# A change to a kernel

A Trainium2 kernel in Tile for eight cores. Each change is traced through the code before it is run; then its result is given, and at the end why.

## The reference

~~~python
import numpy as np
import jax
import jax.numpy as jnp
def _softmax(x, axis=-1):
    return jax.nn.softmax(x, axis=axis)
def _gelu(x):
    return jax.nn.gelu(x, approximate=True)
def _silu(x):
    return jax.nn.silu(x)
def _sigmoid(x):
    return jax.nn.sigmoid(x)
def _layernorm(x, axis=-1, eps=1e-05):
    m = jnp.mean(x, axis=axis, keepdims=True)
    v = jnp.var(x, axis=axis, keepdims=True)
    return (x - m) / jnp.sqrt(v + eps)
def _scatter_add(tgt, idx, src, axis=0):
    return tgt.at[idx].add(src)
def _segment_sum(src, seg, n):
    return jax.ops.segment_sum(src, seg, n)
kernel_name = 'mk_seq_postln_d1_jaxref_r8_5776bb'
def setup_float32(seed: int=0):
    np.random.seed(seed)
    _w = jnp.asarray
    def _L0_attn_setup():
        import jax, jax.numpy as jnp
        import numpy as np
        EMBED_DIM = 128
        VALUE_DIM = 256
        NUM_HEADS = 8
        KEY_DIM = EMBED_DIM // NUM_HEADS
        HEAD_DIM = VALUE_DIM // NUM_HEADS
        EPS = 1e-05
        B, S = (2, 256)
        def _xavier(k, shape, gain):
            a = gain * np.sqrt(6.0 / (shape[0] + shape[1]))
            return jax.random.uniform(k, shape, jnp.float32, -a, a)
        def _rel_pos(slen):
            lin = jnp.linspace(0.0, 1.0, KEY_DIM // 2)
            angle = jnp.repeat(1.0 / 10000.0 ** lin, 2)
            decay = jnp.log1p(-2.0 ** (-5.0 - jnp.arange(NUM_HEADS, dtype=jnp.float32)))
            idx = jnp.arange(slen, dtype=jnp.float32)
            sin = jnp.sin(idx[:, None] * angle[None, :])
            cos = jnp.cos(idx[:, None] * angle[None, :])
            diff = idx[:, None] - idx[None, :]
            m = jnp.where(diff[None] >= 0, jnp.exp(diff[None] * decay[:, None, None]), 0.0)
            m = m / jnp.sqrt(m.sum(-1, keepdims=True))
            return (sin, cos, m)
        def _rotate_every_two(x):
            x1 = x[..., ::2]
            x2 = x[..., 1::2]
            return jnp.stack((-x2, x1), axis=-1).reshape(x.shape)
        key = jax.random.key(0)
        ks = jax.random.split(key, 6)
        g = 2.0 ** (-2.5)
        return {'x': jax.random.normal(ks[0], (B, S, EMBED_DIM), jnp.float32), 'wq': _xavier(ks[1], (EMBED_DIM, EMBED_DIM), g), 'wk': _xavier(ks[2], (EMBED_DIM, EMBED_DIM), g), 'wv': _xavier(ks[3], (EMBED_DIM, VALUE_DIM), g), 'wg': _xavier(ks[4], (EMBED_DIM, VALUE_DIM), g), 'wo': _xavier(ks[5], (VALUE_DIM, EMBED_DIM), 1.0)}
    _L0_attn_in = _L0_attn_setup()
    def _L0_ffn_setup():
        import jax, jax.numpy as jnp
        import numpy as np
        E = 8
        H = 128
        F = 128
        K = 2
        B, T = (2, 128)
        key = jax.random.key(0)
        k1, k2, k3, k4 = jax.random.split(key, 4)
        return {'hidden_states': jax.random.normal(k1, (B, T, H), dtype=jnp.float32), 'router_weight': jax.random.normal(k2, (E, H), dtype=jnp.float32), 'gate_up_proj': jax.random.normal(k3, (E, 2 * F, H), dtype=jnp.float32), 'down_proj': jax.random.normal(k4, (E, H, F), dtype=jnp.float32)}
    _L0_ffn_in = _L0_ffn_setup()
    _d = {'L0_attn_x': _L0_attn_in['x'], 'L0_attn_wq': _L0_attn_in['wq'], 'L0_attn_wk': _L0_attn_in['wk'], 'L0_attn_wv': _L0_attn_in['wv'], 'L0_attn_wg': _L0_attn_in['wg'], 'L0_attn_wo': _L0_attn_in['wo'], 'L0_ffn_router_weight': _L0_ffn_in['router_weight'], 'L0_ffn_gate_up_proj': _L0_ffn_in['gate_up_proj'], 'L0_ffn_down_proj': _L0_ffn_in['down_proj']}
    _x0 = _d['L0_attn_x']
    _d['L0_attn_x'] = jax.random.normal(jax.random.fold_in(jax.random.key(0), 1), (8, 1024, 128), dtype=_x0.dtype)
    del _x0
    return _d
def reference_float32(L0_attn_x, L0_attn_wq, L0_attn_wk, L0_attn_wv, L0_attn_wg, L0_attn_wo, L0_ffn_router_weight, L0_ffn_gate_up_proj, L0_ffn_down_proj):
    def _L0_attn_ref(x, wq, wk, wv, wg, wo):
        import jax, jax.numpy as jnp
        import numpy as np
        EMBED_DIM = 128
        VALUE_DIM = 256
        NUM_HEADS = 8
        KEY_DIM = EMBED_DIM // NUM_HEADS
        HEAD_DIM = VALUE_DIM // NUM_HEADS
        EPS = 1e-05
        B, S = (2, 256)
        def _xavier(k, shape, gain):
            a = gain * np.sqrt(6.0 / (shape[0] + shape[1]))
            return jax.random.uniform(k, shape, jnp.float32, -a, a)
        def _rel_pos(slen):
            lin = jnp.linspace(0.0, 1.0, KEY_DIM // 2)
            angle = jnp.repeat(1.0 / 10000.0 ** lin, 2)
            decay = jnp.log1p(-2.0 ** (-5.0 - jnp.arange(NUM_HEADS, dtype=jnp.float32)))
            idx = jnp.arange(slen, dtype=jnp.float32)
            sin = jnp.sin(idx[:, None] * angle[None, :])
            cos = jnp.cos(idx[:, None] * angle[None, :])
            diff = idx[:, None] - idx[None, :]
            m = jnp.where(diff[None] >= 0, jnp.exp(diff[None] * decay[:, None, None]), 0.0)
            m = m / jnp.sqrt(m.sum(-1, keepdims=True))
            return (sin, cos, m)
        def _rotate_every_two(x):
            x1 = x[..., ::2]
            x2 = x[..., 1::2]
            return jnp.stack((-x2, x1), axis=-1).reshape(x.shape)
        b, s, _ = x.shape
        sin, cos, mask = _rel_pos(s)
        q = x @ wq
        k = x @ wk * KEY_DIM ** (-0.5)
        v = x @ wv
        g = x @ wg
        q = q.reshape(b, s, NUM_HEADS, KEY_DIM).transpose(0, 2, 1, 3)
        k = k.reshape(b, s, NUM_HEADS, KEY_DIM).transpose(0, 2, 1, 3)
        qr = q * cos + _rotate_every_two(q) * sin
        kr = k * cos + _rotate_every_two(k) * sin
        vr = v.reshape(b, s, NUM_HEADS, HEAD_DIM).transpose(0, 2, 1, 3)
        qk = jnp.einsum('bhik,bhjk->bhij', qr, kr) * mask[None]
        denom = jnp.clip(jnp.abs(jax.lax.stop_gradient(qk).sum(-1, keepdims=True)), 1.0, None)
        qk = qk / denom
        out = jnp.einsum('bhij,bhjd->bihd', qk, vr)
        out = out * jax.lax.rsqrt(jnp.mean(out * out, axis=-1, keepdims=True) + EPS)
        out = out.reshape(b, s, VALUE_DIM)
        out = jax.nn.silu(g) * out
        return out @ wo
    def _L0_ffn_ref(hidden_states, router_weight, gate_up_proj, down_proj):
        import jax, jax.numpy as jnp
        import numpy as np
        E = 8
        H = 128
        F = 128
        K = 2
        B, T = (2, 128)
        b, t, h_dim = hidden_states.shape
        h = hidden_states.reshape(-1, h_dim)
        logits = h @ router_weight.T
        probs = jax.nn.softmax(logits, axis=-1)
        top_v, top_i = jax.lax.top_k(probs, K)
        top_v = top_v / top_v.sum(axis=-1, keepdims=True)
        combine = (jax.nn.one_hot(top_i, E, dtype=top_v.dtype) * top_v[..., None]).sum(axis=1)
        combine = combine.T
        def body(acc, xs):
            gu, dp, w = xs
            gate, up = jnp.split(h @ gu.T, 2, axis=-1)
            out = jax.nn.silu(gate) * up @ dp.T
            return (acc + w[:, None] * out, None)
        acc0 = jnp.zeros_like(h)
        final, _ = jax.lax.scan(body, acc0, (gate_up_proj, down_proj, combine))
        return final.reshape(b, t, h_dim)
    x = L0_attn_x
    x = _layernorm(x + _L0_attn_ref(x, L0_attn_wq, L0_attn_wk, L0_attn_wv, L0_attn_wg, L0_attn_wo), axis=-1)
    x = _layernorm(x + _L0_ffn_ref(x, L0_ffn_router_weight, L0_ffn_gate_up_proj, L0_ffn_down_proj), axis=-1)
    return x
_drawn_inputs = setup_float32
def setup_float32(seed=0):
    import zlib
    import numpy as np
    out = dict(_drawn_inputs(seed))
    spreads = {}
    factors = {}
    for name, (base, spread) in spreads.items():
        noise = np.random.default_rng([zlib.crc32(name.encode()), seed]).standard_normal(out[name].shape)
        drawn = base * np.exp(spread * noise) if base else spread * noise
        out[name] = jnp.asarray(drawn.astype(out[name].dtype))
    for name, factor in factors.items():
        out[name] = (out[name] * factor).astype(out[name].dtype)
    return out
def setup_inputs():
    return {k: jnp.asarray(v).astype(jnp.bfloat16) for k, v in setup_float32(0).items()}
def reference(**inputs):
    out = reference_float32(**{k: v.astype(jnp.float32) for k, v in inputs.items()})
    return jax.tree.map(lambda v: v.astype(jnp.bfloat16), out)
~~~

## The kernel

This version passes the check below.

~~~python
import ml_dtypes
import numpy as np
from concourse import bass, mybir
A = mybir.AluOpType
F = mybir.ActivationFunctionType
AX = mybir.AxisListType
bf = mybir.dt.bfloat16
f32 = mybir.dt.float32
i32 = mybir.dt.int32
u32 = mybir.dt.uint32
S, D, NH, KD, HD = 1024, 128, 8, 16, 32
NC_, G, GT = 8, 4, 256
EPS = 1e-5
def input_shard_spec():
    return {"L0_attn_x": (("core_a", "core_b", "hbm"), None, None)}
def _tables():
    lin = np.linspace(0.0, 1.0, KD // 2, dtype=np.float32)
    ang = np.repeat((1.0 / np.float32(10000.0) ** lin).astype(np.float32), 2).astype(np.float64)
    pos = np.arange(S, dtype=np.float64)
    ld = np.log1p(-(2.0 ** (-5.0 - np.arange(NH, dtype=np.float64))))
    cos, sin = np.cos(pos[:, None] * ang), np.sin(pos[:, None] * ang)
    sgn = np.where(np.arange(KD) % 2 == 0, -1.0, 1.0)
    norm = np.cumsum(np.exp(pos[:, None] * ld[None, :]), axis=0)
    qs = np.exp((pos[:, None] - S / 2) * ld) / np.sqrt(norm)
    ks = np.exp(-(pos[:, None] - S / 2) * ld) * KD**-0.5
    q = np.stack([cos[:, None, :] * qs[:, :, None], (sin * sgn)[:, None, :] * qs[:, :, None]], axis=2)
    q = q.reshape(S, 2, 128).transpose(2, 1, 0)
    k = np.stack([cos[:, None, :] * ks[:, :, None], (sin * sgn)[:, None, :] * ks[:, :, None]], axis=1)
    k = k.reshape(NC_, 128, 256).transpose(1, 0, 2)
    b = ml_dtypes.bfloat16
    return np.ascontiguousarray(q).astype(b), np.ascontiguousarray(k).astype(b)
def _consts():
    b = ml_dtypes.bfloat16
    eye = np.eye(128)
    tri = (np.arange(128)[:, None] <= np.arange(128)[None, :]).astype(np.float64)
    cen = eye - 1.0 / 128
    blk = (np.arange(128)[:, None] // 32 == np.arange(4)[None, :]).astype(np.float64)
    ones = np.ones((128, 1))
    return np.concatenate([eye, tri, cen, blk, blk / 32, ones], axis=1).astype(b)
def _sel():
    s = np.zeros((8, 2, 128))
    for h in range(8):
        s[h, h // 4, (h % 4) * 32 : (h % 4) * 32 + 32] = 1
    return s.astype(ml_dtypes.bfloat16)
def kernel(tc, ins, outs):
    nc = tc.nc
    V, SC, P, T = nc.vector, nc.scalar, nc.gpsimd, nc.tensor
    x, out = ins["L0_attn_x"], outs[0]
    qnp, knp = _tables()
    qtab_d = nc.inline_tensor(qnp, name="qtab_c")
    ktab_d = nc.inline_tensor(knp, name="ktab_c")
    const_d = nc.inline_tensor(_consts(), name="misc_c")
    sel_d = nc.inline_tensor(_sel(), name="sel_c")
    iota_d = nc.inline_tensor(np.tile(np.arange(8, dtype=np.float32), (128, 1)), name="iota_c")
    with (
        tc.sbuf_pool(name="one", bufs=1) as one,
        tc.sbuf_pool(name="two", bufs=2) as two,
        tc.tile_pool(name="dr", bufs=1, space=bass.MemoryType.DRAM) as dr,
        tc.psum_pool(name="pst", bufs=1) as pst,
        tc.psum_pool(name="pa", bufs=2) as pa,
        tc.psum_pool(name="pc", bufs=2) as pc,
        tc.psum_pool(name="pq", bufs=3) as pq_,
    ):
        def ba(shape, dt, name):
            return pa.tile(shape, dt, name=name, tag="a")
        def bc(shape, dt, name):
            return pc.tile(shape, dt, name=name, tag="c")
        def bs(shape, dt, name):
            return pq_.tile(shape, dt, name=name, tag="s")
        xs = one.tile([128, NC_, 128], bf, name="xs")
        cst = one.tile([128, 393], bf, name="cst")
        sel = one.tile([8, 2, 128], bf, name="sel")
        W = one.tile([128, 512], bf, name="W")
        wg = one.tile([128, 2, 128], bf, name="wg")
        wq = one.tile([128, 128], bf, name="wq")
        qtab = one.tile([128, 2, S], bf, name="qtab")
        ktab = one.tile([128, NC_, 256], bf, name="ktab")
        gu = one.tile([128, 16, 128], bf, name="gu")
        dn = one.tile([128, 8, 128], bf, name="dn")
        wo = one.tile([128, 2, 128], bf, name="wo")
        rw = one.tile([8, 128], bf, name="rw")
        iota = one.tile([128, 8], f32, name="iota")
        xv = x[0].rearrange("(c p) d -> p c d", p=128)
        nc.sync.dma_start(out=xs[:, 0:4], in_=xv[:, 0:4])
        nc.scalar.dma_start(out=cst[:], in_=const_d[:])
        nc.scalar.dma_start(out=W[:, 0:128], in_=ins["L0_attn_wk"][:])
        nc.sync.dma_start(out=W[:, 256:512], in_=ins["L0_attn_wv"][:])
        nc.scalar.dma_start(out=wq[:], in_=ins["L0_attn_wq"][:])
        nc.sync.dma_start(out=ktab[:, 0:4], in_=ktab_d[:, 0:4])
        nc.sync.dma_start(out=qtab[:, :, 0:512], in_=qtab_d[:, :, 0:512])
        nc.sync.dma_start(out=wg[:].rearrange("p k d -> p (k d)"), in_=ins["L0_attn_wg"][:])
        nc.sync.dma_start(out=xs[:, 4:8], in_=xv[:, 4:8])
        nc.sync.dma_start(out=ktab[:, 4:8], in_=ktab_d[:, 4:8])
        nc.sync.dma_start(out=qtab[:, :, 512:1024], in_=qtab_d[:, :, 512:1024])
        nc.sync.dma_start(out=wo[:], in_=ins["L0_attn_wo"].rearrange("(k p) d -> p k d", p=128))
        nc.sync.dma_start(out=rw[:], in_=ins["L0_ffn_router_weight"][:])
        nc.sync.dma_start(out=sel[:], in_=sel_d[:])
        nc.sync.dma_start(out=iota[:], in_=iota_d[:])
        nc.sync.dma_start(out=gu[:], in_=ins["L0_ffn_gate_up_proj"].rearrange("e (u f) h -> f (e u) h", u=2))
        nc.sync.dma_start(out=dn[:], in_=ins["L0_ffn_down_proj"].rearrange("e h f -> h e f"))
        ident, tri, cen = cst[:, 0:128], cst[:, 128:256], cst[:, 256:384]
        blk4, blkm, ones = cst[:, 384:388], cst[:, 388:392], cst[:, 392:393]
        zero = one.tile([128, 512], bf, name="zero")
        V.memset(zero[:], 0.0)
        v = one.tile([128, NC_, NH, 33], bf, name="v")
        V.memset(v[:, :, :, 32:33], 1.0)
        mhalf = one.tile([128, 2], f32, name="mhalf")
        V.memset(mhalf[:], -0.5)
        Wq2 = one.tile([128, 2, 4, 2, KD], bf, name="Wq2")
        wk2 = W[:, 0:256].rearrange("p (s m two) -> p s m two", s=2, two=2)
        P.tensor_copy(wk2[:, 1, :, 0], wk2[:, 0, :, 1])
        P.tensor_copy(wk2[:, 1, :, 1], wk2[:, 0, :, 0])
        wqv = wq[:].rearrange("p (t h d) -> p t h d", t=2, h=4)
        wqs = wq[:].rearrange("p (t h m two) -> p t h m two", t=2, h=4, two=2)
        for t in range(2):
            P.tensor_copy(Wq2[:, t, :, 0], wqv[:, t])
            w2v = Wq2[:, t, :, 1].rearrange("p h (m two) -> p h m two", two=2)
            P.tensor_copy(w2v[:, :, :, 0], wqs[:, t, :, :, 1])
            P.tensor_copy(w2v[:, :, :, 1], wqs[:, t, :, :, 0])
        xT = one.tile([128, S], bf, name="xT")
        def make_xT(hf):
            p_ = ba([128, 512], bf, "p_xT")
            for c in range(4):
                T.transpose(p_[:, c * 128 : c * 128 + 128], xs[:, hf * 4 + c], ident)
            V.tensor_copy(xT[:, hf * 512 : hf * 512 + 512], p_[:])
        wo_c = one.tile([128, 2, 136], bf, name="wo_c")
        wr_lo = one.tile([128, 2, 8], bf, name="wr_lo")
        cx = one.tile([128, 136], bf, name="cx")
        rw_lo = one.tile([128, 8], bf, name="rw_lo")
        def prep_router():
            V.tensor_copy(cx[:, 0:128], cen)
            p_ = bc([128, 8], bf, "p_rw")
            T.transpose(p_[:], rw[:], ident[0:8, 0:8])
            rwT = one.tile([128, 8], bf, name="rwT")
            V.tensor_copy(rwT[:], p_[:])
            p2 = bc([128, 8], f32, "p_rwc")
            T.matmul(p2[:], lhsT=cen, rhs=rwT[:], start=True, stop=True)
            V.tensor_copy(cx[:, 128:136], p2[:])
            V.tensor_tensor(rw_lo[:], p2[:], cx[:, 128:136], A.subtract)
            pw = bc([128, 2, 128], bf, "p_woT")
            for k in range(2):
                T.transpose(pw[:, k], wo[:, k], ident)
            woT = one.tile([128, 2, 128], bf, name="woT")
            V.tensor_copy(woT[:], pw[:])
            pr = bc([128, 2, 136], f32, "p_wr")
            for k in range(2):
                T.matmul(pr[:, k], lhsT=woT[:, k], rhs=cx[:], start=True, stop=False)
                T.matmul(pr[:, k, 128:136], lhsT=woT[:, k], rhs=rw_lo[:], start=False, stop=True)
            V.tensor_copy(wo_c[:], pr[:])
            V.tensor_tensor(wr_lo[:], pr[:, :, 128:136], wo_c[:, :, 128:136], A.subtract)
        guT = one.tile([128, 16, 128], bf, name="guT")
        dnTc = one.tile([128, 8, 128], bf, name="dnTc")
        def prep_experts():
            for b in range(2):
                p_ = bs([128, 8, 128], bf, "p_ew")
                for i in range(8):
                    T.transpose(p_[:, i], gu[:, b * 8 + i], ident)
                V.tensor_copy(guT[:, b * 8 : b * 8 + 8], p_[:])
            for b in range(2):
                p_ = bs([128, 4, 128], f32, "p_ed")
                for i in range(4):
                    T.matmul(p_[:, i], lhsT=dn[:, b * 4 + i], rhs=cen, start=True, stop=True)
                SC.copy(dnTc[:, b * 4 : b * 4 + 4], p_[:])
        Q2 = one.tile([128, 2, S], bf, name="Q2")
        K2 = one.tile([128, 2, S], bf, name="K2")
        kr = one.tile([128, NC_, NH, 2, KD], bf, name="kr")
        sgT = one.tile([128, 2, S], bf, name="sgT")
        def project(g):
            gs = slice(g * GT, g * GT + GT)
            pks = []
            for cc in range(2):
                c = 2 * g + cc
                p1 = ba([128, 512], f32, "p_kv")
                T.matmul(p1[:], lhsT=xT[:, c * 128 : c * 128 + 128], rhs=W[:], start=True, stop=True)
                pp = two.tile([128, 2, 128], bf, name="kprod")
                V.tensor_tensor(pp[:].rearrange("p s d -> p (s d)"), p1[:, 0:256], ktab[:, c], A.mult)
                SC.copy(v[:, c, :, 0:32], p1[:, 256:512].rearrange("p (h d) -> p h d", h=NH))
                a0, a1 = (
                    pp[:, s].rearrange("p (h d) -> p h d", h=NH).unsqueeze(2).to_broadcast([128, NH, 2, KD]) for s in range(2)
                )
                P.tensor_tensor(kr[:, c], a0, a1, A.add)
            pq = ba([128, 2, GT], f32, "p_q")
            for t in range(2):
                T.matmul(pq[:, t], lhsT=Wq2[:, t].rearrange("p h s d -> p (h s d)"), rhs=xT[:, gs], start=True, stop=True)
            V.tensor_tensor(Q2[:, :, gs], pq[:], qtab[:, :, gs], A.mult)
            p2 = ba([128, 2, GT], f32, "p_g")
            for t in range(2):
                T.matmul(p2[:, t], lhsT=wg[:, t], rhs=xT[:, gs], start=True, stop=True)
            SC.activation(sgT[:, :, gs], p2[:], F.Silu)
            pk = ba([128, 2, 2, 128], bf, "p_kT")
            for cc in range(2):
                for t in range(2):
                    T.transpose(pk[:, t, cc], kr[:, 2 * g + cc, 4 * t : 4 * t + 4].rearrange("p h s d -> p (h s d)"), ident)
            SC.copy(K2[:, :, gs].rearrange("p t (c j) -> p t c j", c=2), pk[:])
        st = pst.tile([128, 2, 33], f32, name="st")
        stb = [one.tile([128, 2, 33], bf, name=f"stb{i}") for i in range(2)]
        kb = [one.tile([128, 2, 4], bf, name=f"kb{i}") for i in range(2)]
        def scores(g):
            sm = []
            for r in range(4):
                rows = slice(32 * r, 32 * r + 32)
                s_ = bs([128, 2, 2, 128], f32, f"p_s{r}")
                for cc in range(2):
                    sl = slice((2 * g + cc) * 128, (2 * g + cc) * 128 + 128)
                    for t in range(2):
                        T.matmul(
                            s_[:, cc, t], lhsT=K2[rows, t, sl], rhs=Q2[rows, t, sl], start=True, stop=True, tile_position=(32 * r, 0)
                        )
                m_ = two.tile([128, 2, 2, 128], bf, name=f"sm{r}")
                sm.append(m_)
                mv, sv = (a[:].rearrange("p c t i -> p (c t) i") for a in (m_, s_))
                if r < 2:
                    V.tensor_tensor(mv, sv, tri.unsqueeze(1).to_broadcast([128, 4, 128]), A.mult)
                else:
                    SC.copy(mv, sv)
                    P.affine_select(
                        mv, mv, pattern=[[0, 4], [1, 128]], compare_op=A.is_ge, fill=0.0, base=0, channel_multiplier=-1
                    )
            av = ba([128, 2, GT], f32, "p_av")
            stat = bc([128, 2, 2, NH], f32, "p_stat")
            T.matmul(av[:].rearrange("p t i -> p (t i)"), lhsT=ident, rhs=zero[:], start=True, stop=True)
            T.matmul(stat[:].rearrange("p c k h -> p (c k h)"), lhsT=ident, rhs=zero[:, 0:32], start=True, stop=False)
            for cc in range(2):
                c = 2 * g + cc
                sl = slice(c * 128, c * 128 + 128)
                ol = slice(cc * 128, cc * 128 + 128)
                if c < NC_ - 1:
                    if c == 0:
                        T.matmul(st[:].rearrange("p t d -> p (t d)"), lhsT=ident, rhs=zero[:, 0:66], start=True, stop=True)
                    for t in range(2):
                        for r in range(4):
                            T.matmul(
                                st[32 * r : 32 * r + 32, t],
                                lhsT=kr[:, c, 4 * t + r].rearrange("p s d -> p (s d)"),
                                rhs=v[:, c, 4 * t + r],
                                start=False,
                                stop=True,
                                skip_group_check=True,
                                tile_position=(0, 32 * r),
                            )
                    V.tensor_copy(stb[(c + 1) % 2][:], st[:])
                    V.tensor_tensor(
                        kb[(c + 1) % 2][:],
                        st[:, :, 32:33].to_broadcast([128, 2, 4]),
                        blk4.unsqueeze(1).to_broadcast([128, 2, 4]),
                        A.mult,
                    )
                for t in range(2):
                    if c > 0:
                        for r in range(4):
                            rows = slice(32 * r, 32 * r + 32)
                            T.matmul(
                                av[rows, t, ol],
                                lhsT=stb[c % 2][rows, t, 0:32],
                                rhs=Q2[rows, t, sl],
                                start=False,
                                stop=False,
                                tile_position=(32 * r, 32 * r),
                                skip_group_check=True,
                            )
                        T.matmul(stat[:, cc, 0, 4 * t : 4 * t + 4], lhsT=Q2[:, t, sl], rhs=kb[c % 2][:, t], start=False, stop=False)
                    for r in range(4):
                        h = 4 * t + r
                        T.matmul(
                            av[32 * r : 32 * r + 32, t, ol],
                            lhsT=v[:, c, h, 0:32],
                            rhs=sm[r][:, cc, t],
                            start=False,
                            stop=True,
                            tile_position=(0, 32 * r),
                            skip_group_check=True,
                        )
                        T.matmul(stat[:, cc, 0, h : h + 1], lhsT=sm[r][:, cc, t], rhs=ones, start=False, stop=False)
            gs = slice(g * GT, g * GT + GT)
            sq = two.tile([128, 2, GT], bf, name="sq")
            SC.activation(sq[:], av[:], F.Square)
            g1 = two.tile([128, 2, GT], bf, name="g1")
            V.tensor_tensor(g1[:], av[:], sgT[:, :, gs], A.mult)
            for cc in range(2):
                for t in range(2):
                    T.matmul(
                        stat[:, cc, 1, 4 * t : 4 * t + 4],
                        lhsT=sq[:, t, cc * 128 : cc * 128 + 128],
                        rhs=blkm,
                        start=False,
                        stop=(cc == 1 and t == 1),
                    )
            return stat, g1
        def attend(g, stat, g1):
            a = two.tile([128, 2, NH], f32, name="den")
            SC.activation(a[:], stat[:, :, 0], F.Square, scale=EPS**0.5)
            tt = two.tile([128, 2, NH], f32, name="tt")
            V.scalar_tensor_tensor(tt[:], a[:], EPS, stat[:, :, 1], A.max, A.add)
            rb_ = two.tile([128, 2, NH], bf, name="rmsr")
            rsqrt(tt[:], [128, 2, NH], rb_[:])
            pr = bc([8, 2, 128], bf, "p_rT")
            for cc in range(2):
                T.transpose(pr[:, cc], rb_[:, cc], ident)
            rT = two.tile([8, 2, 128], bf, name="rT")
            V.tensor_copy(rT[:], pr[:])
            pb_ = bc([128, 2, GT], f32, "p_rb")
            for t in range(2):
                T.matmul(pb_[:, t], lhsT=sel[:, t], rhs=rT[:].rearrange("e c t -> e (c t)"), start=True, stop=True)
            gT = two.tile([128, 2, GT], bf, name="gT")
            V.tensor_tensor(gT[:], g1[:], pb_[:], A.mult)
            pz = bc([128, 2, 136], f32, "p_z")
            for cc in range(2):
                c = 2 * g + cc
                lx = xT[:, c * 128 : c * 128 + 128]
                z = pz[:, cc]
                T.matmul(z, lhsT=lx, rhs=cx[:], start=True, stop=False)
                T.matmul(z[:, 128:136], lhsT=lx, rhs=rw_lo[:], start=False, stop=False)
                for k in range(2):
                    lg = gT[:, k, cc * 128 : cc * 128 + 128]
                    T.matmul(z, lhsT=lg, rhs=wo_c[:, k], start=False, stop=False)
                    T.matmul(z[:, 128:136], lhsT=lg, rhs=wr_lo[:, k], start=False, stop=(k == 1))
            ssz = two.tile([128, 2], f32, name="ssz")
            junk = two.tile([128, 128], bf, name="junk")
            for cc in range(2):
                SC.activation(junk[:], pz[:, cc, 0:128], F.Square, accum_out=ssz[:, cc : cc + 1])
            m8 = two.tile([128, 2, 8], f32, name="m8")
            x8 = two.tile([128, 2, 8], u32, name="x8")
            L = two.tile([128, 2, 8], f32, name="L")
            V.tensor_copy(L[:], pz[:, :, 128:136])
            for cc in range(2):
                V.max(m8[:, cc], L[:, cc])
            for cc in range(2):
                V.max_index(x8[:, cc], m8[:, cc], L[:, cc])
            xf = two.tile([128, 2, 2], f32, name="xf")
            V.tensor_copy(xf[:], x8[:, :, 0:2])
            d = two.tile([128, 2], f32, name="d")
            V.tensor_tensor(d[:], m8[:, :, 0], m8[:, :, 1], A.subtract)
            rstd = ln_rstd(ssz)
            h = two.tile([128, 2, 128], bf, name="h")
            for cc in range(2):
                SC.activation(h[:, cc], pz[:, cc, 0:128], F.Copy, scale=rstd[:, cc : cc + 1])
            eq = two.tile([128, 4, 8], f32, name="eq")
            V.tensor_tensor(
                eq[:],
                iota[:].unsqueeze(1).to_broadcast([128, 4, 8]),
                xf[:].rearrange("p c q -> p (c q)").unsqueeze(2).to_broadcast([128, 4, 8]),
                A.is_equal,
            )
            P.tensor_tensor(d[:], d[:], rstd[:], A.mult)
            th = two.tile([128, 2], f32, name="th")
            SC.activation(th[:], d[:], F.Tanh, scale=0.5)
            wv = two.tile([128, 2, 2], f32, name="wv")
            P.tensor_scalar(wv[:, :, 0], th[:], 0.5, 0.5, A.mult, A.add)
            P.tensor_scalar(wv[:, :, 1], th[:], -0.5, 0.5, A.mult, A.add)
            wt = two.tile([128, 2, 2, 8], f32, name="wt")
            P.tensor_tensor(
                wt[:].rearrange("p c q e -> p (c q) e"),
                eq[:],
                wv[:].rearrange("p c q -> p (c q)").unsqueeze(2).to_broadcast([128, 4, 8]),
                A.mult,
            )
            wc = two.tile([128, 2, 8], bf, name="wc")
            P.tensor_tensor(wc[:], wt[:, :, 0], wt[:, :, 1], A.add)
            ph = bc([128, 2, 128], bf, "p_hT")
            for cc in range(2):
                T.transpose(ph[:, cc], h[:, cc], ident)
            V.tensor_copy(hT[:, g * GT : g * GT + GT].rearrange("p (c t) -> p c t", c=2), ph[:])
            pw = bc([8, 2, 128], bf, "p_wT")
            for cc in range(2):
                T.transpose(pw[:, cc], wc[:, cc], ident)
            wT = two.tile([8, 2, 128], bf, name="wT")
            V.tensor_copy(wT[:], pw[:])
            nc.sync.dma_start(out=wdr[g], in_=wT[:].rearrange("e c t -> e (c t)"))
            nc.sync.dma_start(
                out=wbc[g][:],
                in_=wdr[g].rearrange("e t -> (e t)").unsqueeze(0).to_broadcast([128, 8 * GT]),
            )
        def rsqrt(t, shape, dst):
            y = two.tile(shape, f32, name="rs_y")
            a = two.tile(shape, f32, name="rs_a")
            V.tensor_scalar(y[:].bitcast(i32), t.bitcast(i32), -0.5, float(0x5F3759DF), A.mult, A.add)
            for it in range(2):
                V.scalar_tensor_tensor(a[:], y[:], -0.5, t, A.mult, A.mult)
                V.tensor_tensor(a[:], a[:], y[:], A.mult)
                V.scalar_tensor_tensor(dst if it == 1 else y[:], a[:], 1.5, y[:], A.add, A.mult)
        def ln_rstd(ss):
            t = two.tile([128, 2], f32, name="ln_t")
            P.tensor_scalar(t[:], ss[:], 1.0 / D, EPS, A.mult, A.add)
            r = two.tile([128, 2], f32, name="ln_r")
            P.tensor_tensor(r[:], t[:], mhalf[:], A.pow)
            return r
        hT = one.tile([128, S], bf, name="hT")
        wdr = [dr.tile([8, GT], bf, name=f"wdr{g}") for g in range(G)]
        wbc = [one.tile([128, 8 * GT], bf, name=f"wbc{g}") for g in range(G)]
        mine = [one.tile([128, 2, 128], bf, name=f"mine{g}") for g in range(G)]
        recv = [one.tile([128, 8, 256], bf, name=f"recv{g}") for g in range(G)]
        def moe(g):
            hs = hT[:, g * GT : g * GT + GT]
            act = two.tile([128, 8, GT], bf, name="act")
            for e2 in range(4):
                pg_ = bs([128, 2, GT], f32, "p_gate")
                for j in range(2):
                    T.matmul(pg_[:, j], lhsT=guT[:, 4 * e2 + 2 * j], rhs=hs, start=True, stop=True)
                pu = bs([128, 2, GT], f32, "p_up")
                for j in range(2):
                    T.matmul(pu[:, j], lhsT=guT[:, 4 * e2 + 2 * j + 1], rhs=hs, start=True, stop=True)
                sl_ = two.tile([128, 2, GT], bf, name="silu")
                SC.activation(sl_[:], pg_[:], F.Silu)
                t_ = two.tile([128, 2, GT], bf, name="tmul")
                V.tensor_tensor(t_[:], sl_[:], pu[:], A.mult)
                (P if e2 == 0 else V).tensor_tensor(
                    act[:, 2 * e2 : 2 * e2 + 2],
                    t_[:],
                    wbc[g][:].rearrange("p (e t) -> p e t", e=8)[:, 2 * e2 : 2 * e2 + 2],
                    A.mult,
                )
            py = ba([128, 2, 128], f32, "p_y")
            T.matmul(py[:].rearrange("p k d -> p (k d)"), lhsT=ident, rhs=zero[:, 0:256], start=True, stop=False)
            for k in range(2):
                T.matmul(py[:, k], lhsT=hs[:, k::2], rhs=cen, start=False, stop=False)
            for e in (2, 3, 4, 5, 6, 7, 0, 1):
                for k in range(2):
                    T.matmul(py[:, k], lhsT=act[:, e, k::2], rhs=dnTc[:, e], start=False, stop=(e == 1 and k == 1))
            ssy = two.tile([128, 2], f32, name="ssy")
            junk = two.tile([128, 128], bf, name="junk")
            for k in range(2):
                SC.activation(junk[:], py[:, k], F.Square, accum_out=ssy[:, k : k + 1])
            r = ln_rstd(ssy)
            V.tensor_scalar(mine[g][:, 0], py[:, 0], r[:, 0:1], None, A.mult)
            SC.activation(mine[g][:, 1], py[:, 1], F.Copy, scale=r[:, 1:2])
        ov = out.rearrange("r (g p k) d -> g p r (k d)", g=G, p=128, k=2)
        with tc.collective(replica_groups=[list(range(8))], shared_outs=[r[:] for r in recv], sems=G) as cc:
            def finish(g):
                moe(g)
                cc.remote_dma_broadcast_einops(
                    recv[g][:], mine[g][:].rearrange("p k d -> p (k d)"), remote_sem=cc.sems[g], repeat="R p f -> S p R f"
                )
                cc.wait_inc(cc.sems[g], 16, acquire=[recv[g][:]])
                nc.sync.dma_start(out=ov[g], in_=recv[g][:])
            make_xT(0)
            project(0)
            project(1)
            make_xT(1)
            prep_router()
            s0 = scores(0)
            s1 = scores(1)
            attend(0, *s0)
            project(2)
            prep_experts()
            project(3)
            s2 = scores(2)
            attend(1, *s1)
            finish(0)
            s3 = scores(3)
            attend(2, *s2)
            finish(1)
            attend(3, *s3)
            finish(2)
            finish(3)
~~~

## The check

Each version is built for the chip and then run in the instruction-level simulator with its race detector on. The run must end, and the outputs must be finite and agree with the reference within bounds. A version can fail by a data race, a semaphore race, a deadlock, NaN or inf, wrong values, a read of memory that it has not written, or a refusal by the build. The simulator fills memory that was never written with NaN and refuses most reads of bytes that still belong to an earlier tile. Tile gives a tile its slot at its first write; tiles of one tag take their slots in the order in which the code first writes them, while other ready work may be reordered; a deadlock over slots is found when the kernel is built.

## Change 1, to the kernel above

~~~diff
--- before.py
+++ after.py
@@ -193,8 +193,8 @@
                     T.transpose(pk[:, t, cc], kr[:, 2 * g + cc, 4 * t : 4 * t + 4].rearrange("p h s d -> p (h s d)"), ident)
             SC.copy(K2[:, :, gs].rearrange("p t (c j) -> p t c j", c=2), pk[:])
         st = pst.tile([128, 2, 33], f32, name="st")
-        stb = [one.tile([128, 2, 33], bf, name=f"stb{i}") for i in range(2)]
-        kb = [one.tile([128, 2, 4], bf, name=f"kb{i}") for i in range(2)]
+        stb = [one.tile([128, 2, 33], bf, name=f"stb{i}") for i in range(NC_)]
+        kb = [one.tile([128, 2, 4], bf, name=f"kb{i}") for i in range(NC_)]
         def scores(g):
             sm = []
             for r in range(4):
@@ -222,8 +222,6 @@
             T.matmul(stat[:].rearrange("p c k h -> p (c k h)"), lhsT=ident, rhs=zero[:, 0:32], start=True, stop=False)
             for cc in range(2):
                 c = 2 * g + cc
-                sl = slice(c * 128, c * 128 + 128)
-                ol = slice(cc * 128, cc * 128 + 128)
                 if c < NC_ - 1:
                     if c == 0:
                         T.matmul(st[:].rearrange("p t d -> p (t d)"), lhsT=ident, rhs=zero[:, 0:66], start=True, stop=True)
@@ -238,38 +236,46 @@
                                 skip_group_check=True,
                                 tile_position=(0, 32 * r),
                             )
-                    V.tensor_copy(stb[(c + 1) % 2][:], st[:])
+                    V.tensor_copy(stb[c + 1][:], st[:])
                     V.tensor_tensor(
-                        kb[(c + 1) % 2][:],
+                        kb[c + 1][:],
                         st[:, :, 32:33].to_broadcast([128, 2, 4]),
                         blk4.unsqueeze(1).to_broadcast([128, 2, 4]),
                         A.mult,
                     )
-                for t in range(2):
-                    if c > 0:
+            cs = [(cc, 2 * g + cc, slice((2 * g + cc) * 128, (2 * g + cc) * 128 + 128), slice(cc * 128, cc * 128 + 128)) for cc in range(2)]
+            for cc, c, sl, ol in cs:
+                if c > 0:
+                    for t in range(2):
                         for r in range(4):
                             rows = slice(32 * r, 32 * r + 32)
                             T.matmul(
                                 av[rows, t, ol],
-                                lhsT=stb[c % 2][rows, t, 0:32],
+                                lhsT=stb[c][rows, t, 0:32],
                                 rhs=Q2[rows, t, sl],
                                 start=False,
                                 stop=False,
                                 tile_position=(32 * r, 32 * r),
                                 skip_group_check=True,
                             )
-                        T.matmul(stat[:, cc, 0, 4 * t : 4 * t + 4], lhsT=Q2[:, t, sl], rhs=kb[c % 2][:, t], start=False, stop=False)
+            for cc, c, sl, ol in cs:
+                for t in range(2):
                     for r in range(4):
-                        h = 4 * t + r
                         T.matmul(
                             av[32 * r : 32 * r + 32, t, ol],
-                            lhsT=v[:, c, h, 0:32],
+                            lhsT=v[:, c, 4 * t + r, 0:32],
                             rhs=sm[r][:, cc, t],
                             start=False,
                             stop=True,
                             tile_position=(0, 32 * r),
                             skip_group_check=True,
                         )
+            for cc, c, sl, ol in cs:
+                for t in range(2):
+                    if c > 0:
+                        T.matmul(stat[:, cc, 0, 4 * t : 4 * t + 4], lhsT=Q2[:, t, sl], rhs=kb[c][:, t], start=False, stop=False)
+                    for r in range(4):
+                        h = 4 * t + r
                         T.matmul(stat[:, cc, 0, h : h + 1], lhsT=sm[r][:, cc, t], rhs=ones, start=False, stop=False)
             gs = slice(g * GT, g * GT + GT)
             sq = two.tile([128, 2, GT], bf, name="sq")
~~~

### Trace

1. The diff, hunk by hunk.
 - Hunk 1: `stb` and `kb` grow from 2 tiles each to `NC_` = 8 each, in pool `one` (bufs=1), names `stb0..7`, `kb0..7`.
 - Hunk 2: the per-chunk `sl`, `ol` inside the first `cc` loop go away; that loop keeps only the `st` update.
 - Hunk 3: the copies out of `st` go to `stb[c + 1]` and `kb[c + 1]`. The single `cc` loop over `av` and `stat` becomes three loops over `cs`: inter-chunk `av` (reads `stb[c]`), intra-chunk `av` (reads `v`, `sm[r]`), then all `stat` matmuls (reads `kb[c]`, `sm[r]`, `ones`). PSUM tiles touched: `st` (pst), `av` (tag a), `stat` (tag c).

2. Indices of `stb` and `kb`. Writes occur under `if c < NC_ - 1`, so c = 0..6 writes indices 1..7. Reads occur under `c > 0`, so c = 1..7 reads indices 1..7. List length 8 covers index 7. Index 0 is never written or read; Tile gives a slot at first write, so `stb0` and `kb0` are tiles without accesses. Does an unused tile make the build refuse? Nothing printed allocates it: the slot comes at the first write, and its tag is its own name, so no other tile waits on it. No printed line turns that into a failure.

3. Who writes each index before its read, by trip. g=0: c=0 writes 1 from st after chunk 0; c=1 writes 2 after chunks 0 and 1. The reads: c=0 skipped, c=1 reads `stb[1]`, holding chunk 0 only. That is the state before chunk 1, as in the old code, where `c % 2` = 1 was written at c=0. g=1: c=2 writes 3, c=3 writes 4; reads are `stb[2]` (written in g=0) and `stb[3]`. g=3: c=6 writes 7, c=7 writes none; reads are 6 (from g=2, c=5) and 7. All values match the old ones.

4. Would two buffers have been wrong under the new order? At g=1 the old indices would be: c=2 writes 1, c=3 writes 0, while the read for c=2 wants 0 after c=3's write. The widening to 8 names removes that: each index has exactly one write.

5. `st` accumulation across chunks. c=0: zero matmul with start=True over 66 columns, 128 partitions, bits set for those columns. Later matmuls use start=False and add. The copy of `st` at c=0 must precede the matmuls of c=1 into `st`. Both accesses are traced in code order on one tile: `V.tensor_copy(stb[c + 1][:], st[:])` and the `kb` op read, then the matmul writes, so Tile puts a WAR wait on PE for DVE. Previously `av` matmuls lay between; now PE reaches c=1's `st` matmuls sooner and stalls for the copy. That is time, not order. The `st` pool has one bank of its own, so no other tile collides.

6. `av` accumulation bits. `av` is [128, 2, 256] f32 = 2048 bytes, one bank, seeded by the `zero` matmul with start=True, 512 columns, all four quadrants. Every later matmul has start=False, so order of additions matters only to fp32 rounding. No later start=True matmul targets that bank while it is live. Inter-chunk writes now finish for both `cc` before the intra writes begin.

7. Row-tile concurrency into one PSUM bank. The Trainium skill's PSUM page says two TensorE writes from different row tiles into one bank × quadrant collide, while different column tiles may share a bank. Inter matmuls use `tile_position=(32 * r, 32 * r)`: row tile r writes quadrant r. Within the run r=0..3 each goes to its own quadrant. Between t=0 and t=1, quadrant r is again written by row tile r only. The intra matmuls, `(0, 32 * r)`, have K=128 and cover all row groups, writing quadrant r. The transition from inter to intra existed before: at t, four inter matmuls, a stat matmul, then the intra ones. Now the last inter matmul of cc=1 (r=3, quadrant 3) is followed at once by the intra r=0 (quadrant 0). Do these overlap badly? An intra matmul uses row group r=3's rows as part of K=128, column group 0. For the same quadrant: inter r=0 at t=1, cc=1 is three matmuls before intra r=0, with the same quadrant 0. The old code had inter r=0, r=1, r=2, r=3, one stat, intra r=0. The removed stat matmul is a full 128-row, 128-column one. The TensorE page says matmuls start and complete in program order; the skill's collision case is between different row tiles of one tiling mode, whereas here a full-row tile shares every row group with the inter tiles. For full-K work the rows of group 0 are occupied by the inter r=0 until done. So nothing separates them worse than before in kind; intra → inter also happened at t=0 → t=1 in the old code without any stat for quadrant 3 except the single-column one.

8. The dialect's group flags. Inter matmuls carry stop=False and skip_group_check=True; intra ones stop=True with skip. Now stop=True at cc=0 intra is followed by start=False at cc=1 intra. The old code did that as well across t and cc. Per the PSUM page stop has no observable effect on hardware. The skip flag is retained on both.

9. `stat` group. [128, 2, 2, 8] f32 = 128 bytes, one bank, opened by the zero matmul start=True stop=False over 32 columns. All following are start=False stop=False, ending with the `sq` matmul stop=True at cc=1, t=1. Nothing in the reorder changes that set: 7·8 kb matmuls, 16 `ones` per group. For column h of cc, the addends are kb (c>0) then ones, the same order. Seeded columns for k=1 are untouched until `sq`.

10. Count correctness of the third loop: t in 0..1, r in 0..3, `h = 4 * t + r`, `sl` from the tuple. c=0: `slice(0,128)`; c=7: `slice(896,1024)`, `ol` = `slice(128,256)`. `v[:, c, 4 * t + r, 0:32]` equals the old `h`. The step 9 figure of 56 is wrong: kb matmuls are 2 per chunk with c>0, 14 in all, the same as before.

11. Slots and deadlock. Among the first writes in `scores`, those of the four `s` tiles, `sm`, `av` then `stat` are unchanged; release of each still follows the same readers, `sq` and `g1` for `av`. New cycles? `st` matmuls wait on DVE copies, which need only `st`, `blk4` and fresh tiles; DVE's preceding `sm` products need `s` tiles already written. No copy waits for `av`. Across groups, g=1's write no longer waits for earlier reads of `stb`, so those edges are removed.

12. Space. Six extra `stb` at 66 × 2 = 132 bytes and six `kb` at 16 bytes: under 2 KiB with padding. The existing large tiles: wbc 16 KiB, recv 16 KiB, mine 2 KiB, guT, gu 8 KiB, Q2, K2, kr, sgT, qtab, ktab 4 KiB each, others and `two` a few tens; far below about 208 KiB.

13. Operands: lhsT `stb[c][rows, t, 0:32]` and rhs `Q2[rows, ...]` start at the same partition 32r; unchanged shapes. Names `cs`, `sl`, `ol` do not leak: `gs` is separate, the `sq` loop uses `cc` alone.

14. Weighing. The riskiest new access is the late read of `stb[c]` and `kb[c]` after both state updates; `V.tensor_copy(stb[c + 1][:], st[:])` into a tile per chunk closes it. The same set of products is summed in each column, and no fault has been found; the forecast is a pass.

Verdict before the run: it passes the check (chance of passing: 93 in 100).

### Result

The version passed the check.

## Why change 1 passed

A near version gave wrong values:

~~~text
AssertionError: relative error 1.037813e-01 > 2e-2
assert 0.1037812523991977 < 0.02
~~~

From that version to this one:

~~~diff
--- before.py
+++ after.py
@@ -194,6 +194,6 @@
             SC.copy(K2[:, :, gs].rearrange("p t (c j) -> p t c j", c=2), pk[:])
         st = pst.tile([128, 2, 33], f32, name="st")
-        stb = [one.tile([128, 2, 33], bf, name=f"stb{i}") for i in range(2)]
-        kb = [one.tile([128, 2, 4], bf, name=f"kb{i}") for i in range(2)]
+        stb = [one.tile([128, 2, 33], bf, name=f"stb{i}") for i in range(NC_)]
+        kb = [one.tile([128, 2, 4], bf, name=f"kb{i}") for i in range(NC_)]
         def scores(g):
             sm = []
@@ -237,7 +237,7 @@
                                 tile_position=(0, 32 * r),
                             )
-                    V.tensor_copy(stb[(c + 1) % 2][:], st[:])
+                    V.tensor_copy(stb[c + 1][:], st[:])
                     V.tensor_tensor(
-                        kb[(c + 1) % 2][:],
+                        kb[c + 1][:],
                         st[:, :, 32:33].to_broadcast([128, 2, 4]),
                         blk4.unsqueeze(1).to_broadcast([128, 2, 4]),
@@ -252,5 +252,5 @@
                             T.matmul(
                                 av[rows, t, ol],
-                                lhsT=stb[c % 2][rows, t, 0:32],
+                                lhsT=stb[c][rows, t, 0:32],
                                 rhs=Q2[rows, t, sl],
                                 start=False,
@@ -274,5 +274,5 @@
                 for t in range(2):
                     if c > 0:
-                        T.matmul(stat[:, cc, 0, 4 * t : 4 * t + 4], lhsT=Q2[:, t, sl], rhs=kb[c % 2][:, t], start=False, stop=False)
+                        T.matmul(stat[:, cc, 0, 4 * t : 4 * t + 4], lhsT=Q2[:, t, sl], rhs=kb[c][:, t], start=False, stop=False)
                     for r in range(4):
                         h = 4 * t + r
~~~

The fragile place is the prefix state. The first `cc` loop now performs all state updates of a group before any matmul of that group reads `stb` or `kb`, so in groups 1 and 2 three versions are live at once: the one that chunk 2g still has to read and the two just written. `V.tensor_copy(stb[c + 1][:], st[:])` with lists of `NC_` tiles keeps it right: indices 1 to 7 are each written once and read as `stb[c]`, `kb[c]`.

The near version has the split loops but keeps `% 2`. In group 1, c=2 writes slot 1 and c=3 writes slot 0. The later read for c=2 takes `stb[0]`, which by then holds the sum through chunk 3 instead of chunk 1. Tile orders accesses as the code writes them, so this is neither a race nor an unwritten read, only wrong data: "relative error 1.037813e-01 > 2e-2". Only even chunks can suffer. Chunk 1 reads slot 1, which c=1 does not overwrite, and each odd chunk likewise keeps its slot; in group 3, c=6 writes slot 1 and c=7 writes nothing, so slot 0 still holds the state through chunk 5 and chunk 6 is right. The wrong chunks are therefore 2 and 4.

The added tiles are small, and `av` and `stat` receive the same products.

The trace in hindsight. Steps 3 and 4 decided it, and the near run confirms step 4. Step 3 says "g=3: c=6 writes 7, c=7 writes none; reads are 6", which recounts correctly. Step 9's "7·8 kb matmuls" is false: two per chunk for c = 1 to 7 make 14, as step 10 corrected. Step 9's "16 `ones` per group" is right: 2 × 2 × 4. Step 7's "three matmuls before intra r=0" is false: r=0, 1, 2, 3 and then the intra matmul put it four before, with three between. Step 7 left the row-tile overlap partly argued; the pass settles it for the simulator only, the chip is not run. Step 2's doubt over the unused `stb0` and `kb0` is settled: the build accepted them. Step 4's "each index has exactly one write" holds for indices 1 to 7 only, since index 0 has none, as step 2 says.

To carry over. When a loop that writes and reads a rotating buffer is split so that several writes precede the reads, count the versions live between a write and its last read and compare with the number of buffers; dependency tracking will not flag an overwritten value.
